# Preparation phase and first layernorm statistics: key-projection centring by transpose, work moved from VectorE to ScalarE, group order changed, early unused matmuls

A Trainium2 kernel in raw Bass, reviewed for correctness before it was run.

## The reference

~~~python
import numpy as np
import jax
import jax.numpy as jnp
def _softmax(x, axis=-1):
    return jax.nn.softmax(x, axis=axis)
def _gelu(x):
    return jax.nn.gelu(x, approximate=True)
def _silu(x):
    return jax.nn.silu(x)
def _sigmoid(x):
    return jax.nn.sigmoid(x)
def _layernorm(x, axis=-1, eps=1e-05):
    m = jnp.mean(x, axis=axis, keepdims=True)
    v = jnp.var(x, axis=axis, keepdims=True)
    return (x - m) / jnp.sqrt(v + eps)
def _scatter_add(tgt, idx, src, axis=0):
    return tgt.at[idx].add(src)
def _segment_sum(src, seg, n):
    return jax.ops.segment_sum(src, seg, n)
kernel_name = 'mk_flamingo_gated_d1_seqx_r4_15c073'
def setup_inputs(seed: int=0):
    np.random.seed(seed)
    _w = jnp.asarray
    def _rec_inputs():
        import jax
        import jax.numpy as jnp
        _rk = jax.random.key(seed)
        x = -0.0003929 + 0.9999 * jax.random.normal(jax.random.fold_in(_rk, 1), (4, 1024, 256), jnp.float32)
        _lenS = 1024 - jax.random.randint(jax.random.fold_in(_rk, 7), (4,), 0, max(1, 1024 // 4) + 1, jnp.int32)
        _lenS2 = 77 - jax.random.randint(jax.random.fold_in(_rk, 8), (4,), 0, max(1, 77 // 4) + 1, jnp.int32)
        _ctx_1024P = jax.random.normal(jax.random.fold_in(_rk, 11), (4, 16, 256), jnp.float32)
        _ctx_1024c = jax.random.dirichlet(jax.random.fold_in(_rk, 511), 0.3 * jnp.ones((16,), jnp.float32), (4, 77))
        _ctx_1024t = jnp.einsum('bsk,bkd->bsd', _ctx_1024c, _ctx_1024P)
        _ctx_1024t = _ctx_1024t * jax.lax.rsqrt(jnp.mean(jnp.square(_ctx_1024t)) + 1e-12) * 0.953939
        ctx_1024 = 2.81802e-05 + 1.00001 * (_ctx_1024t + 0.3 * jax.random.normal(jax.random.fold_in(_rk, 611), (4, 77, 256), jnp.float32))
        fside_1xSxS2_0 = 0.000675642 + 1.00031 * jax.random.normal(jax.random.fold_in(_rk, 12), (1, 1024, 77), jnp.float32)
        _g = jax.random.normal(jax.random.fold_in(_rk, 9001), (2, 1), jnp.float32)
        _g = jnp.sign(_g) * jnp.maximum(jnp.abs(_g), 1.0) + (_g == 0) * 1.0
        g_xattn = _g[0]
        g_ffn = _g[1]
        return (x, ctx_1024, fside_1xSxS2_0, g_xattn, g_ffn)
    x, ctx_1024, fside_1xSxS2_0, g_xattn, g_ffn = _rec_inputs()
    def _L0_xattn_setup():
        import jax, jax.numpy as jnp
        import numpy as np
        import math
        D = 256
        B, S = (8, 512)
        def _proj(x, W1, b1, W2, b2):
            h = jnp.einsum('bsd,od->bso', x, W1) + b1
            return jnp.einsum('bsd,od->bso', h, W2) + b2
        key = jax.random.key(seed)
        ks = jax.random.split(key, 8)
        q = jax.random.normal(ks[0], (B, S, D), dtype=jnp.float32)
        k = jax.random.normal(ks[1], (B, S, D), dtype=jnp.float32)
        v1 = jax.random.normal(ks[2], (B, S, D), dtype=jnp.float32)
        mask = jax.random.normal(ks[3], (1, S, S), dtype=jnp.float32)
        lim = 1.0 / math.sqrt(D)
        W1 = jax.random.uniform(ks[4], (D, D), jnp.float32, -lim, lim)
        b1 = jax.random.uniform(ks[5], (D,), jnp.float32, -lim, lim)
        W2 = jax.random.uniform(ks[6], (D, D), jnp.float32, -lim, lim)
        b2 = jax.random.uniform(ks[7], (D,), jnp.float32, -lim, lim)
        return {'q': q, 'k': k, 'v1': v1, 'mask': mask, 'W1': W1, 'b1': b1, 'W2': W2, 'b2': b2}
    _L0_xattn_all = _L0_xattn_setup()
    _L0_xattn_in = {k: v for k, v in _L0_xattn_all.items() if k in ('W1', 'b1', 'W2', 'b2')}
    del _L0_xattn_all
    def _L0_ffn_setup():
        import jax, jax.numpy as jnp
        import numpy as np
        B, S, DIM, FFN, E = (4, 512, 256, 1024, 8)
        key = jax.random.key(seed)
        k0, k1, k2, k3 = jax.random.split(key, 4)
        scale = 0.02
        return {'hidden_states': jax.random.normal(k0, (B, S, DIM), jnp.float32), 'router_w': jax.random.normal(k1, (DIM, E), jnp.float32) * scale, 'router_b': jnp.zeros((E,), jnp.float32), 'w1': jax.random.normal(k2, (E, DIM, 2 * FFN), jnp.float32) * scale, 'w2': jax.random.normal(k3, (E, FFN, DIM), jnp.float32) * scale}
    _L0_ffn_all = _L0_ffn_setup()
    _L0_ffn_in = {k: v for k, v in _L0_ffn_all.items() if k in ('router_w', 'router_b', 'w1', 'w2')}
    del _L0_ffn_all
    return {'x': x, 'ctx_1024': ctx_1024, 'fside_1xSxS2_0': fside_1xSxS2_0, 'g_xattn': g_xattn, 'g_ffn': g_ffn, 'L0_xattn_W1': _L0_xattn_in['W1'], 'L0_xattn_b1': _L0_xattn_in['b1'], 'L0_xattn_W2': _L0_xattn_in['W2'], 'L0_xattn_b2': _L0_xattn_in['b2'], 'L0_ffn_router_w': _L0_ffn_in['router_w'], 'L0_ffn_router_b': _L0_ffn_in['router_b'], 'L0_ffn_w1': _L0_ffn_in['w1'], 'L0_ffn_w2': _L0_ffn_in['w2']}
def reference(x, ctx_1024, fside_1xSxS2_0, g_xattn, g_ffn, L0_xattn_W1, L0_xattn_b1, L0_xattn_W2, L0_xattn_b2, L0_ffn_router_w, L0_ffn_router_b, L0_ffn_w1, L0_ffn_w2):
    import jax
    import jax.numpy as jnp
    def _L0_xattn_ref(q, k, v1, mask, W1, b1, W2, b2):
        import jax, jax.numpy as jnp
        import numpy as np
        import math
        D = 256
        B, S = (8, 512)
        def _proj(x, W1, b1, W2, b2):
            h = jnp.einsum('bsd,od->bso', x, W1) + b1
            return jnp.einsum('bsd,od->bso', h, W2) + b2
        qp = _proj(q, W1, b1, W2, b2)
        kp = _proj(k, W1, b1, W2, b2)
        scale = 1.0 / math.sqrt(qp.shape[-1])
        qk = jnp.einsum('bqd,bkd->bqk', qp, kp) * scale
        qk = qk + mask
        attn = jax.nn.softmax(qk, axis=-1)
        return jnp.einsum('bqk,bkd->bqd', attn, v1)
    def _L0_ffn_ref(hidden_states, router_w, router_b, w1, w2):
        import jax, jax.numpy as jnp
        import numpy as np
        B, S, DIM, FFN, E = (4, 512, 256, 1024, 8)
        b, s, d = hidden_states.shape
        x = hidden_states.reshape(-1, d)
        logits = x @ router_w + router_b
        route = jax.nn.softmax(logits, axis=1)
        max_prob = jnp.max(route, axis=1, keepdims=True)
        max_ind = jnp.argmax(route, axis=1)
        out = jnp.zeros_like(x)
        num_experts = w1.shape[0]
        for e in range(num_experts):
            h = x @ w1[e]
            a, g = jnp.split(h, 2, axis=1)
            y = jax.nn.silu(a) * g @ w2[e]
            out = jnp.where((max_ind == e)[:, None], y, out)
        out = out * max_prob
        return out.reshape(b, s, d)
    x = x + jnp.tanh(g_xattn[0]) * _L0_xattn_ref(_layernorm(x, axis=-1), ctx_1024, ctx_1024, fside_1xSxS2_0, L0_xattn_W1, L0_xattn_b1, L0_xattn_W2, L0_xattn_b2)
    x = x + jnp.tanh(g_ffn[0]) * _L0_ffn_ref(_layernorm(x, axis=-1), L0_ffn_router_w, L0_ffn_router_b, L0_ffn_w1, L0_ffn_w2)
    return x
_drawn_inputs = setup_inputs
def setup_inputs(seed=0):
    import zlib
    import numpy as np
    out = dict(_drawn_inputs(seed))
    spreads = {'L0_ffn_router_b': (0.0, 0.8)}
    factors = {'L0_xattn_b1': 8.0,
     'L0_xattn_W2': 3.224,
     'L0_xattn_b2': 8.0,
     'L0_ffn_router_w': 8.0,
     'L0_ffn_w1': 8.0,
     'L0_ffn_w2': 8.0}
    for name, (base, spread) in spreads.items():
        noise = np.random.default_rng([zlib.crc32(name.encode()), seed]).standard_normal(out[name].shape)
        drawn = base * np.exp(spread * noise) if base else spread * noise
        out[name] = jnp.asarray(drawn.astype(out[name].dtype))
    for name, factor in factors.items():
        out[name] = (out[name] * factor).astype(out[name].dtype)
    return out
~~~

## The kernel before

This version passed the check below.

Parts that the change does not touch are left out, as marked.

~~~python
from contextlib import ExitStack
import concourse.bass as bass
from concourse import mybir
FP32 = mybir.dt.float32
FP32R = mybir.dt.float32r
I32 = mybir.dt.int32
FP16 = mybir.dt.float16
ALU = mybir.AluOpType
ACT = mybir.ActivationFunctionType
AX = mybir.AxisListType
P = 128
def flamingo_block(nc, x, ctx_kv, mask, g_xattn, g_ffn, w1, b1, w2, b2, router_w, router_b, e_w1, e_w2, out):
    B, S, D = x.shape
    KEYS = ctx_kv.shape[1]
    E, _, F2 = e_w1.shape
    F = F2 // 2
    DC = D // P
    NG = S // P
    N = B * S
    NT = N // P
    KB = B * KEYS
    EPS = 1e-5
    SCALE = float(D) ** -0.5
    XW = D + E
    X0 = 2
    XROW = X0 + XW
    KEPT = X0 + D
    ROW = KEPT + 1
    KW = KEYS + E
    MIN_TILES = 3
    PIECES = 3
    PW = F2
    EW = PIECES * PW
    MAXT = NT + MIN_TILES * (E - 1)
    COLS = MAXT + 2
    HALF = 512
    HC = HALF // P
    PARTS = ((0, NG - 1), (NG - 1, NG))
    ROUNDS = ((0, 3), (3, 6), (6, NG))
    UNUSED = (2, 2, 11)
    FIRST = 4
    SHARED = NG - 2
    HALF_B = B // 2
    RES = 4
    RW = D + 1
    assert N <= 4096 and B % 2 == 0 and D == 256
    assert DC == 2 and F == 2 * HALF and (F // P) * D == PW and D * F2 == DC * P * PW
    x_groups = x.rearrange("b (s p) d -> s p b d", p=P)
    mask_groups = mask.rearrange("a (s p) k -> p (a s) k", p=P)
    out_rows = out.rearrange("b s d -> (b s) d")
    rows = nc.dram_tensor("residual_rows", (N, ROW), FP32).ap()
# ... lines 52 to 55 left out
    with ExitStack() as top:
# ... lines 57 to 59 left out
        def sem(name):
            return top.enter_context(nc.semaphore(name))
# ... lines 62 to 107 left out
        ones = sb1("ones", [P, P], FP16)
        restart = sb1("restart", [P, E, NT], FP16)
        expert_m8 = sb1("expert_m8", [P, E])
        token_v = sb1("token_v", [P, NT], FP16)
        part_iota = sb1("part_iota", [P, 1])
        logit_tmp = sb1("logit_tmp", [P, B, E])
        prep = ExitStack()
        sb0 = buffers(prep, nc.sbuf_tensor)
        ctx_in = sb0("ctx_in", [KEYS, B, D])
        w1_in, w2_in, w1_c, w2_t = (sb0(name, [P, DC, D]) for name in ("w1_in", "w2_in", "w1_c", "w2_t"))
        w1_mean = sb0("w1_mean", [P, 2, DC])
        ctx_t = sb0("ctx_t", [P, DC, KB])
        m_t, m_c = (x_t[:, 1, k].rearrange("p (c d) -> p c d", c=DC) for k in range(2))
        b1_in = sb0("b1_in", [P, DC])
        b2_in = sb0("b2_in", [P, DC])
        bq = sb0("bq", [P, DC])
        bq_wide = sb0("bq_wide", [P, DC, P])
        router_in = sb0("router_in", [P, DC, E])
        mean_of = sb0("mean_of", [P, P])
        gates_in = sb0("gates_in", [P, 2])
        kp_t = sb0("kp_t", [P, DC, KB])
        prep.close()
# ... lines 130 to 190 left out
        piece_loaded = sem("piece_loaded")
        consts_ready = sem("consts_ready")
        tanh_ready = sem("tanh_ready")
        w2t_psum = sem("w2t_psum")
        w2t_ready = sem("w2t_ready")
        ctxt_psum = sem("ctxt_psum")
        ctxt_ready = [sem(f"ctxt_ready{k}") for k in range(DC)]
        router_mean_psum = sem("router_mean_psum")
        router_c_ready = sem("router_c_ready")
        w1c_step = sem("w1c_step")
        m_psum = sem("m_psum")
        mc_psum = sem("mc_psum")
        mc_ready = sem("mc_ready")
        bq_step = sem("bq_step")
        bq_psum = sem("bq_psum")
        kp_psum = sem("kp_psum")
        kp_ready = [sem(f"kp_ready{k}") for k in range(DC)]
        bias_psum = sem("bias_psum")
        keys_psum = sem("keys_psum")
        keys_ready = sem("keys_ready")
        values_ready = sem("values_ready")
        vr_psum = sem("vr_psum")
        vr_ready = sem("vr_ready")
        bn1_ready = sem("bn1_ready")
        mv1_ready = sem("mv1_ready")
        pool_step = sem("pool_step")
        rstd1_ready = sem("rstd1_ready")
        mt_ready = sem("mt_ready")
        bias_ready = sem("bias_ready")
        tab_ready = sem("tab_ready")
        tab_psum = sem("tab_psum")
        rstd2_ready = sem("rstd2_ready")
        mask_c_ready = sem("mask_c_ready")
# ... lines 224 to 267 left out
        hidden_ready = [sem(f"hidden_ready{j}") for j in range(2)]
        ht_psum = [sem(f"ht_psum{j}") for j in range(2)]
        hhi_ready = [sem(f"hhi_ready{j}") for j in range(2)]
        hlo_ready = [sem(f"hlo_ready{j}") for j in range(2)]
        down_psum = [sem(f"down_psum{j}") for j in range(2)]
        out_ready = sem("out_ready")
        scattered = sem("scattered")
        W_CHUNK = PW // 2
        EARLY = 5
        QUARTERS = 4
        QW = PW // QUARTERS
        N_CHUNK = PIECES * PW // W_CHUNK
        block = top.enter_context(nc.Block())
        @block.sync
        def _(sp):
            sp.dma_start(w2_in[:], w2.rearrange("(c p) d -> p c d", p=P)).then_inc(w2_loaded, 16)
            sp.dma_start(ctx_in[:], ctx_kv.rearrange("b k d -> k b d")).then_inc(ctx_loaded, 16)
            sp.dma_start(w1_in[:], w1.rearrange("(c p) d -> p c d", p=P)).then_inc(w1_loaded, 16)
            for g in range(NG):
                sp.dma_start(x_all[:, g, :, X0:KEPT], x_groups[g]).then_inc(x_loaded[g], 16)
            for k in range(PIECES):
                if k:
                    sp.wait_ge(piece_loaded, 16 * k)
                at = staging[:, k * PW:(k + 1) * PW]
                if k < DC:
                    sp.dma_start(at, e_w1_pieces[k]).then_inc(piece_loaded, 16)
                else:
                    sp.dma_start(at.rearrange("p (c n) -> p c n", n=D), e_w2_pieces[0]).then_inc(piece_loaded, 16)
            for g in range(NG):
                sp.wait_ge(rstd2_ready, g + 1)
                sp.dma_start(rows_groups[g, :, :, 0:KEPT], x_all[:, g, :, 0:KEPT]).then_inc(first_stored if g < FIRST else rows_stored, 16)
            sp.wait_ge(gate_ready, 1)
            with nc.allow_non_contiguous_dma(reason="one gate per row"):
                for b in range(B):
                    sp.dma_start(rows_gate[b], gate[:].rearrange("p (s b o) -> p s b o", b=B, o=1)[:, :, b]).then_inc(gate_stored, 16)
            for p in range(PIECES, E * PIECES):
                e, k = divmod(p, PIECES)
                if p == PIECES + 1:
                    sp.wait_ge(gathered, 32)
                sp.wait_ge(w_ready, p + 1 - PIECES)
                sp.wait_ge(piece_loaded, 16 * p)
                at = staging[:, k * PW:(k + 1) * PW]
                if k < DC:
                    sp.dma_start(at, e_w1_pieces[e * DC + k]).then_inc(piece_loaded, 16)
                else:
                    sp.dma_start(at.rearrange("p (c n) -> p c n", n=D), e_w2_pieces[e]).then_inc(piece_loaded, 16)
        @block.gpsimd
        def _(pool):
            step = [0]
            def link(instruction):
                step[0] += 1
                instruction.then_inc(pool_step, 1)
# ... lines 320 to 323 left out
            nc.gpsimd.memset(mean_of[:], 1.0 / D)
            nc.gpsimd.memset(minus_half[:], -0.5).then_inc(consts_ready, 1)
            nc.gpsimd.memset(restart[:], 1.0)
            link(nc.gpsimd.memset(not_before[:], 0.0))
# ... lines 328 to 331 left out
            nc.gpsimd.iota(part_iota[:], [[0, 1]], base=0, channel_multiplier=1, allow_small_or_imprecise_dtypes=True)
            nc.gpsimd.iota(expert_m8[:], [[1, E]], base=-E, channel_multiplier=0, allow_small_or_imprecise_dtypes=True)
            token_of = token_v[:].rearrange("p (g b) -> p g b", b=B)
            for h in range(2):
                nc.gpsimd.iota(token_of[:, :, h * (B // 2):(h + 1) * (B // 2)], [[P, NG], [S, B // 2]],
                               base=h - (1 - h) * (N // 2), channel_multiplier=1,
                               allow_small_or_imprecise_dtypes=True).then_inc(consts_ready, 1)
            def norm1(first_group, end_group):
                n = (end_group - first_group) * B
                at = slice(first_group, end_group)
                pool.wait_ge(mv1_ready, end_group)
                link(nc.gpsimd.tensor_scalar(var_eps1[:, at], mv1[:, at, :, 1], EPS, None, ALU.add))
                nc.gpsimd.tensor_tensor(out=rstd1[:, at], in0=var_eps1[:, at],
                                        in1=minus_half[:, 0:n].rearrange("p (g b) -> p g b", b=B),
                                        op=ALU.pow).then_inc(rstd1_ready, end_group - first_group)
            def mask1(g):
                if g == 0:
                    pool.wait_ge(mask_loaded, 16)
                    pool.wait_ge(bias_ready, 1)
                if g >= 2:
                    pool.wait_ge(masked_ready, g - 1)
                nc.gpsimd.tensor_tensor(out=mask_c[:, g % 2], in0=bias_c[:].rearrange("p (b k) -> p b k", b=B),
                                        in1=mask_in[:, g:g + 1, :].to_broadcast([P, B, KEYS]),
                                        op=ALU.add).then_inc(mask_c_ready, 1)
            def norm2(g):
                r = g % 2
# ... lines 358 to 366 left out
                nc.gpsimd.tensor_tensor(out=logits[:, g * B:(g + 1) * B], in0=logit_tmp[:],
                                        in1=router_b_all[:].unsqueeze(1).to_broadcast([P, B, E]),
                                        op=ALU.add).then_inc(logits_ready, 1)
                nc.gpsimd.tensor_copy(x_all[:, g, :, 1], rstd2[:, g])
                nc.gpsimd.tensor_tensor(out=x_all[:, g, :, 0], in0=mv2[:, r, :, 0], in1=rstd2[:, g],
                                        op=ALU.mult).then_inc(rstd2_ready, 1)
            def low0(c):
                pool.wait_ge(w_hi_ready, c + 1)
                at = slice(c * W_CHUNK, (c + 1) * W_CHUNK)
                lo = nc.gpsimd.tensor_tensor(out=w_lo[:, at], in0=staging[:, at], in1=w_hi[:, at].bitcast(FP32),
                                             op=ALU.subtract)
                if c % 2:
                    lo.then_inc(w_ready, 1)
            for g in range(EARLY - 1):
                norm1(g, g + 1)
            mask1(0)
            mask1(1)
            norm1(EARLY - 1, EARLY)
            for i in range(NG + 2):
                if 2 <= i + 1 < NG:
                    mask1(i + 1)
                if i < NG - EARLY:
                    norm1(EARLY + i, EARLY + i + 1)
                if 0 <= i - 2 < NG:
                    norm2(i - 2)
                if 0 <= i - 1 < N_CHUNK:
                    low0(i - 1)
# ... lines 394 to 396 left out
            nc.gpsimd.iota(col_iota[:], [[1, COLS], [0, B]], base=0, channel_multiplier=0,
                           allow_small_or_imprecise_dtypes=True).then_inc(iotas_ready, 1)
            def gather_rows(t, index):
                pool.indirect_dma_start(x_sorted[:], None, rows, bass.IndirectOffsetOnAxis(ap=index, axis=0),
                                        bounds_check=last_row(t), oob_is_err=False).then_inc(gathered, 16)
# ... lines 402 to 416 left out
            def index_copies(t):
                pool.wait_ge(gathered, t * 16 + 32)
                if not (isinstance(t, int) and t == 1):
                    pool.wait_ge(scattered, t * 16 - 16)
                nc.gpsimd.tensor_copy(idx_now[:, 0:1], idx_gather[:, bass.ds(t + 2, 1)]).then_inc(idx_now_ready, 1)
                nc.gpsimd.tensor_copy(idx_now[:, 1:2], idx_scatter[:, bass.ds(t - 1, 1)]).then_inc(idx_now_ready, 1)
                pool.wait_ge(idx_now_ready, t * 2)
            def scatter(t, tile_rows):
                limit = last_row(t)
                pool.wait_ge(out_ready, t + 2)
                pool.indirect_dma_start(out_rows, bass.IndirectOffsetOnAxis(ap=idx_now[:, 1:2], axis=0), tile_rows[:],
                                        None, bounds_check=limit, oob_is_err=False).then_inc(scattered, 16)
            def low_part(t):
                piece = pool.value_load(tile_piece[:, bass.ds(t, 1)], min_val=0, max_val=E * PIECES - 1)
# ... lines 431 to 451 left out
            pool.wait_ge(scattered, last_tile * 16)
            nc.gpsimd.tensor_copy(idx_now[:, 1:2], idx_scatter[:, bass.ds(last_tile, 1)]).then_inc(idx_now_ready, 1)
            pool.wait_ge(idx_now_ready, last_tile * 2 + 1)
            scatter(last_tile, out_last)
# ... lines 456 to 458 left out
        def _(act):
# ... lines 460 to 462 left out
            act.dma_start(router_in[:], router_w.rearrange("(c p) e -> p c e", p=P)).then_inc(router_loaded, 16)
            act.dma_start(gates_in[:, 0:1], g_xattn.partition_broadcast(P)).then_inc(gates_loaded, 16)
            act.dma_start(gates_in[:, 1:2], g_ffn.partition_broadcast(P)).then_inc(gates_loaded, 16)
            act.dma_start(mask_in[:], mask_groups).then_inc(mask_loaded, 16)
            act.dma_start(router_b_all[:], router_b.partition_broadcast(P)).then_inc(router_b_loaded, 16)
            act.wait_ge(ctxt_psum, 1)
            nc.scalar.copy(ctx_t[:, 0], ps_s[0][:, 0:KB]).then_inc(ctxt_ready[0], 1)
            act.wait_ge(gates_loaded, 32)
            nc.scalar.activation(tanh_g[:], gates_in[:], ACT.Tanh).then_inc(tanh_ready, 1)
            act.wait_ge(m_psum, 1)
            nc.scalar.copy(m_t[:], ps_p[:].rearrange("p (c d) -> p c d", c=DC)).then_inc(mt_ready, 1)
            def copy_xt(g):
                act.wait_ge(xt1_psum, g + 1)
                if g >= 2:
                    act.wait_ge(scores_psum, g - 1)
                for k in range(DC):
                    last = nc.scalar.copy(x_t[:, g % 2, k], ps_xt[k][:])
                last.then_inc(xt1_ready, 1)
            act.wait_ge(kp_psum, 1)
            act.wait_ge(bq_step, 1)
            nc.scalar.activation(kp_t[:, 0], ps_o[0][:, 0:KB], ACT.Identity, bias=bq[:, 0:1]).then_inc(kp_ready[0], 1)
            copy_xt(0)
            act.wait_ge(keys_psum, 1)
            nc.scalar.mul(keys_t[:, 0, :, 0:KEYS], ps_p[:, 0:KB].rearrange("p (b k) -> p b k", b=B), SCALE
                          ).then_inc(keys_ready, 1)
            def high0(c):
                if c % 2 == 0:
                    act.wait_ge(piece_loaded, 16 * (c // 2 + 1))
                at = slice(c * W_CHUNK, (c + 1) * W_CHUNK)
                nc.scalar.copy(w_hi[:, at], staging[:, at]).then_inc(w_hi_ready, 1)
            def copy_pt(g):
                act.wait_ge(pt_psum, g + 1)
                if g >= 2:
                    act.wait_ge(attn_psum, B * (g - 1))
                nc.scalar.copy(probs_t[:, g % 2], ps_p[0:KEYS, :]).then_inc(pt_ready, 1)
            def softmax(g):
                r = g % 2
# ... lines 500 to 516 left out
            def half_stats(g):
# ... lines 518 to 524 left out
                act.wait_ge(mean2_ready, g - SHARED + 1)
                nc.scalar.mul(mean_bias[:, r], mv2[:, r, 0:HALF_B, 0], -SCALE).then_inc(bias2_ready, 1)
                act.wait_ge(bias2_ready, g - SHARED + 1)
                for b in range(HALF_B):
# ... lines 529 to 536 left out
            for part, (first_group, end_group) in enumerate(PARTS):
                at = slice(first_group * B, end_group * B)
                act.wait_ge(centered, part + 1)
                nc.scalar.activation(work_e[:, at], work_b[:, at], ACT.Exp).then_inc(gate_exp, 1)
            act.wait_ge(tab_psum, 1)
            nc.scalar.copy(tables[:], ps_p[0:4, 0:P]).then_inc(tables_ready, 1)
            act.wait_ge(tables_ready, 1)
            last_tile = act.value_load(last_sorted[:, 0:1], min_val=E * MIN_TILES - 1, max_val=MAXT - 1)
# ... lines 545 to 548 left out
            def residual_copy(t):
                act.wait_ge(gathered, t * 16 + 16)
                act.wait_ge(gathered, t * 16 + 16)
                nc.scalar.copy(residual[:, bass.ds((t & (RES - 1)) * RW, RW)], x_sorted[:, X0:ROW]).then_inc(res_ready, 1)
            def gate_half(t, j, start):
                act.wait_ge(up_psum[j], t + 1)
# ... lines 555 to 564 left out
            def tile(t, start):
# ... lines 566 to 573 left out
                with act.If(piece > 0):
# ... lines 575 to 578 left out
                    act.wait_ge(piece_loaded, (piece + 1) * 16)
                    nc.scalar.copy(w_hi[:, bass.ds(slot + src, PW)], staging[:, bass.ds(src, PW)]).then_inc(w_hi_ready, 1)
                h_high(t, 1, start)
            tile(0, True)
            with act.Fori(1, total) as t:
                tile(t, False)
        @block.vector
        def _(dve):
            def stats1(g):
                dve.wait_ge(x_loaded[g], 16)
                for b in range(B):
                    last = nc.vector.bn_stats(bn1[:, g, b], x_all[:, g, b, X0:KEPT])
                last.then_inc(bn1_ready, 1)
                dve.wait_ge(bn1_ready, g + 1)
                for b in range(B):
                    last = nc.vector.bn_aggr(mv1[:, g, b], bn1[:, g, b])
                last.then_inc(mv1_ready, 1)
            dve.wait_ge(w2t_psum, 1)
            nc.vector.tensor_copy(w2_t[:], ps_o[0][:].rearrange("p (c d) -> p c d", c=DC)).then_inc(w2t_ready, 1)
            dve.wait_ge(w1_loaded, 16)
            nc.vector.tensor_reduce(w1_mean[:, 0], w1_in[:], AX.X, ALU.add).then_inc(w1c_step, 1)
            dve.wait_ge(w1c_step, 1)
            nc.vector.tensor_scalar(w1_mean[:, 1], w1_mean[:, 0], 1.0 / D, None, ALU.mult).then_inc(w1c_step, 1)
            dve.wait_ge(w1c_step, 2)
            nc.vector.tensor_tensor(out=w1_c[:], in0=w1_in[:], in1=w1_mean[:, 1].unsqueeze(2).to_broadcast([P, DC, D]),
                                    op=ALU.subtract).then_inc(w1c_step, 1)
            dve.wait_ge(ctxt_psum, 1)
            nc.vector.tensor_copy(ctx_t[:, 1], ps_s[1][:, 0:KB]).then_inc(ctxt_ready[1], 1)
            dve.wait_ge(router_mean_psum, 1)
            nc.vector.tensor_tensor(out=router_c[:], in0=router_in[:],
                                    in1=ps_xt[0][:, 0:E].unsqueeze(1).to_broadcast([P, DC, E]),
                                    op=ALU.subtract).then_inc(router_c_ready, 1)
            dve.wait_ge(router_c_ready, 1)
            nc.vector.tensor_copy(keys_t[:, :, :, KEYS:KW],
                                  router_c[:].unsqueeze(2).to_broadcast([P, DC, B, E])).then_inc(keys_ready, 1)
            stats1(0)
            stats1(1)
            dve.wait_ge(bq_psum, 1)
            nc.vector.tensor_tensor(out=bq[:], in0=ps_l[:, E:E + DC], in1=b2_in[:], op=ALU.add).then_inc(bq_step, 1)
            dve.wait_ge(bq_step, 1)
            nc.vector.tensor_copy(bq_wide[:], bq[:].unsqueeze(2).to_broadcast([P, DC, P])).then_inc(bq_step, 1)
            stats1(2)
            dve.wait_ge(kp_psum, 1)
            nc.vector.tensor_scalar(kp_t[:, 1], ps_s[0][:, 0:KB], bq[:, 1:2], None, ALU.add).then_inc(kp_ready[1], 1)
            dve.wait_ge(tanh_ready, 1)
            dve.wait_ge(ctx_loaded, 16)
            nc.vector.tensor_scalar(values[:, :, 0:D], ctx_in[:], tanh_g[0:KEYS, 0:1], None, ALU.mult
                                    ).then_inc(values_ready, 1)
            dve.wait_ge(mc_psum, 1)
            nc.vector.tensor_copy(m_c[:], ps_o[1][:].rearrange("p (c d) -> p c d", c=DC)).then_inc(mc_ready, 1)
            stats1(3)
            dve.wait_ge(keys_psum, 1)
            nc.vector.tensor_scalar(keys_t[:, 1, :, 0:KEYS], ps_o[1][:, 0:KB].rearrange("p (b k) -> p b k", b=B), SCALE,
                                    None, ALU.mult).then_inc(keys_ready, 1)
            dve.wait_ge(bias_psum, 1)
            nc.vector.tensor_scalar(bias_c[:], ps_s[1][:, 0:KB], SCALE, None, ALU.mult).then_inc(bias_ready, 1)
            stats1(4)
            def router_values():
                dve.wait_ge(vr_psum, 1)
                nc.vector.tensor_scalar(values[:, :, D:XW], ps_l[0:KEYS, 16:16 + B * E].rearrange("p (b e) -> p b e", b=B),
                                        tanh_g[0:KEYS, 0:1], None, ALU.mult).then_inc(vr_ready, 1)
            def mask_and_max(g):
                r = g % 2
                scored = ps_s[r][:, 0:B * KW].rearrange("p (b k) -> p b k", b=B)
                dve.wait_ge(scores_psum, g + 1)
                dve.wait_ge(mask_c_ready, g + 1)
                if g >= 2:
                    dve.wait_ge(probs_ready, g - 1)
                dve.wait_ge(rstd1_ready, g + 1)
                for b in range(B):
                    last = nc.vector.scalar_tensor_tensor(out=masked[:, r, b], in0=scored[:, b, 0:KEYS],
                                                          scalar=rstd1[:, g, b:b + 1], in1=mask_c[:, r, b],
                                                          op0=ALU.mult, op1=ALU.add)
                last.then_inc(masked_ready, 1)
                nc.vector.tensor_copy(x_all[:, g, :, KEPT:XROW], scored[:, :, KEYS:KW]).then_inc(x_logits_ready, 1)
                dve.wait_ge(masked_ready, g + 1)
                nc.vector.tensor_reduce(neg_max[:, r], masked[:, r], AX.X, ALU.max, negate=True).then_inc(max_ready, 1)
            def invert_sums(g):
                r = g % 2
# ... lines 658 to 660 left out
            def add_attention(g):
                r = g % 2
                dve.wait_ge(x_logits_ready, g + 1)
                for b in range(B):
                    dve.wait_ge(attn_psum, B * g + b + 1)
                    nc.vector.scalar_tensor_tensor(out=x_all[:, g, b, X0:XROW], in0=attended[B * g + b][:, 0:XW],
                                                   scalar=prob_inv[:, r, b:b + 1], in1=x_all[:, g, b, X0:XROW],
                                                   op0=ALU.mult, op1=ALU.add).then_inc(x1_ready, 1)
            def stats2(g):
                r = g % 2
# ... lines 671 to 692 left out
            step = [0]
            def link(instruction):
                step[0] += 1
                instruction.then_inc(route_step, 1)
                dve.wait_ge(route_step, step[0])
            dve.wait_ge(consts_ready, 4)
            for part, (first_group, end_group) in enumerate(PARTS):
                at = slice(first_group * B, end_group * B)
                n = (end_group - first_group) * B
                dve.wait_ge(logits_ready, end_group)
                link(nc.vector.tensor_reduce(best[:, at], logits[:, at], AX.X, ALU.max))
                nc.vector.tensor_tensor(out=work_b[:, at], in0=logits[:, at],
                                        in1=best[:, at].unsqueeze(2).to_broadcast([P, n, E]),
                                        op=ALU.subtract).then_inc(centered, 1)
                dve.wait_ge(centered, part + 1)
                link(nc.vector.scalar_tensor_tensor(out=work_a[:, at], in0=work_b[:, at], scalar=0.0,
# ... lines 709 to 717 left out
            link(nc.vector.reciprocal(recip[:], best[:]))
            nc.vector.tensor_scalar(gate[:], recip[:], tanh_g[:, 1:2], None, ALU.mult).then_inc(gate_ready, 1)
            nc.vector.memset(bounds[:, 0:1], 0.0)
            cum_et = cum[:].rearrange("p (e t) -> p e t", t=NT)
# ... lines 722 to 744 left out
            for r, (first_group, end_group) in enumerate(ROUNDS):
# ... lines 746 to 756 left out
                nc.vector.tensor_tensor(out=col_hot[:, at], in0=col_hot[:, at], in1=of_token(token_v[:], COLS),
                                        op=ALU.mult).then_inc(hot_ready, 1)
            dve.wait_ge(lists_step, 1)
            link(nc.vector.tensor_scalar(past_hole[:], ps_s[0][:, 0:COLS], 0.0, None, ALU.is_gt))
            nc.vector.scalar_tensor_tensor(out=idx_gather[:], in0=ps_s[0][:, 0:COLS], scalar=float(N // 2),
                                           in1=past_hole[:], op0=ALU.add, op1=ALU.subtract).then_inc(lists_ready, 1)
            nc.vector.tensor_scalar(empty[:], ps_s[0][:, 0:COLS], 0.0, float(N), ALU.is_equal, ALU.mult
                                    ).then_inc(lists_ready, 1)
            dve.wait_ge(lists_ready, 2)
            nc.vector.tensor_tensor(out=idx_scatter[:], in0=idx_gather[:], in1=empty[:], op=ALU.add).then_inc(lists_ready, 1)
            link(nc.vector.tensor_scalar(tab_w[:, 0], bounds[:, 0:E], part_iota[:], None, ALU.is_le))
            link(nc.vector.tensor_tensor(out=tab_w[:, 1], in0=tab_w[:, 0], in1=bounds[:, 0:E], op=ALU.mult))
# ... lines 769 to 777 left out
            nc.vector.scalar_tensor_tensor(out=tab[:, 2:3], in0=tab_k[:, 2:3], scalar=float(E * PIECES),
                                           in1=tab_k[:, 2:3], op0=ALU.is_lt, op1=ALU.mult).then_inc(tab_ready, 1)
            def norm(t):
                dve.wait_ge(gathered, t * 16 + 16)
                if not (isinstance(t, int) and t == 0):
                    dve.wait_ge(xt_psum, t)
                nc.vector.tensor_scalar(x_norm[:], x_sorted[:, X0:KEPT], x_sorted[:, 1:2], x_sorted[:, 0:1],
                                        ALU.mult, ALU.subtract).then_inc(xnorm_ready, 1)
            def x_low(t):
                dve.wait_ge(xhi_ready, t + 1)
                nc.vector.tensor_tensor(out=xt_lo[:], in0=px[:, 0:D].rearrange("p (k n) -> p k n", k=DC),
                                        in1=xt_hi[:].bitcast(FP32), op=ALU.subtract).then_inc(xlo_ready, 1)
            def multiply(t, j, start):
                dve.wait_ge(silu_ready[j], t + 1)
# ... lines 792 to 795 left out
            def h_low(t, j):
                dve.wait_ge(hhi_ready[j], t + 1)
                nc.vector.tensor_tensor(out=ht_lo[:, j], in0=ph[j][:], in1=ht_hi[:, j].bitcast(FP32),
                                        op=ALU.subtract).then_inc(hlo_ready[j], 1)
            def finish(t, tile_rows, down_rows):
                if tile_rows is out_tile and not (isinstance(t, int) and t == 0):
                    dve.wait_ge(scattered, t * 16)
                dve.wait_ge(down_psum[1], t + 2)
                nc.vector.scalar_tensor_tensor(out=tile_rows[:], in0=down_rows[:, 0:D], scalar=residual[:, bass.ds((t & (RES - 1)) * RW + D, 1)],
                                               in1=residual[:, bass.ds((t & (RES - 1)) * RW, D)], op0=ALU.mult,
                                               op1=ALU.add).then_inc(out_ready, 1)
            def tile(t, start):
                multiply(t, 0, start)
# ... lines 809 to 827 left out
        def _(pe):
            mm = nc.tensor.matmul
            def transpose_tokens(g):
                pe.wait_ge(x_loaded[g], 16)
                if g:
                    pe.wait_ge(xt1_ready, g)
                for k in range(DC):
                    for b in range(B):
                        last = nc.tensor.transpose(ps_xt[k][:, b * P:(b + 1) * P], x_all[:, g, b, X0 + k * P:X0 + (k + 1) * P],
                                                   ident[:])
                last.then_inc(xt1_psum, 1)
            pe.wait_ge(consts_ready, 1)
            pe.wait_ge(w2_loaded, 16)
            for k in range(DC):
                for oc in range(DC):
                    last = nc.tensor.transpose(ps_o[0][:, k * D + oc * P:k * D + (oc + 1) * P],
                                               w2_in[:, oc, k * P:(k + 1) * P], ident[:])
            last.then_inc(w2t_psum, 1)
            pe.wait_ge(ctx_loaded, 16)
            for dc in range(DC):
                for b in range(B):
                    last = nc.tensor.transpose(ps_s[dc][:, b * KEYS:(b + 1) * KEYS], ctx_in[:, b, dc * P:(dc + 1) * P],
                                               ident[0:KEYS, 0:KEYS])
            last.then_inc(ctxt_psum, 1)
            pe.wait_ge(router_loaded, 16)
            pe.wait_ge(consts_ready, 2)
            for k in range(DC):
                last = mm(ps_xt[0][:, 0:E], mean_of[:], router_in[:, k], start=k == 0, stop=k == DC - 1)
            last.then_inc(router_mean_psum, 1)
            pe.wait_ge(w2t_ready, 1)
            pe.wait_ge(w1_loaded, 16)
            for dc in range(DC):
                for k in range(DC):
                    last = mm(ps_p[:, dc * D:(dc + 1) * D], w1_in[:, k, dc * P:(dc + 1) * P], w2_t[:, k], start=k == 0,
                              stop=k == DC - 1)
            last.then_inc(m_psum, 1)
            pe.wait_ge(b_loaded, 32)
            for oc in range(DC):
                for k in range(DC):
                    last = mm(ps_l[:, E + oc:E + oc + 1], w2_t[:, k, oc * P:(oc + 1) * P], b1_in[:, k:k + 1],
                              start=k == 0, stop=k == DC - 1)
            last.then_inc(bq_psum, 1)
            for k in range(DC):
                pe.wait_ge(ctxt_ready[k], 1)
            pe.wait_ge(mt_ready, 1)
            for oc in range(DC):
                for k in range(DC):
                    last = mm((ps_o[0], ps_s[0])[oc][:, 0:KB], m_t[:, k, oc * P:(oc + 1) * P], ctx_t[:, k], start=k == 0,
                              stop=k == DC - 1)
            last.then_inc(kp_psum, 1)
            pe.wait_ge(w1c_step, 3)
            for oc in range(DC):
                for k in range(DC):
                    last = mm(ps_o[1][:, oc * D:(oc + 1) * D], w2_t[:, k, oc * P:(oc + 1) * P], w1_c[:, k], start=k == 0,
                              stop=k == DC - 1)
            last.then_inc(mc_psum, 1)
            pe.wait_ge(router_c_ready, 1)
            transpose_tokens(0)
            for k in range(DC):
                pe.wait_ge(kp_ready[k], 1)
            pe.wait_ge(mc_ready, 1)
            for dc in range(DC):
                for k in range(DC):
                    last = mm((ps_p, ps_o[1])[dc][:, 0:KB], m_c[:, k, dc * P:(dc + 1) * P], kp_t[:, k], start=k == 0,
                              stop=k == DC - 1)
            last.then_inc(keys_psum, 1)
            pe.wait_ge(bq_step, 2)
            for k in range(DC):
                last = mm(ps_s[1][:, 0:KB], bq_wide[:, k], kp_t[:, k], start=k == 0, stop=k == DC - 1)
            last.then_inc(bias_psum, 1)
            def transpose_probs(g):
                pe.wait_ge(probs_ready, g + 1)
                if g:
                    pe.wait_ge(pt_ready, g)
                for b in range(B):
# ... lines 903 to 914 left out
            def attend(g):
                pe.wait_ge(pt_ready, g + 1)
                for b in range(B):
                    if 3 <= B * g + b < NT - 1:
                        pe.wait_ge(x1_ready, B * g + b - 2)
                    mm(attended[B * g + b][:, 0:XW], probs_t[:, g % 2, b * P:(b + 1) * P], values[:, b], start=True,
                       stop=True).then_inc(attn_psum, 1)
            def router_by_keys():
                for b in range(B):
# ... lines 924 to 926 left out
                last.then_inc(vr_psum, 1)
            pe.wait_ge(keys_ready, 3)
            for i in range(NG + 2):
                if i == 1:
                    pe.wait_ge(bias_ready, 1)
                if i < NG:
                    scores(i)
# ... lines 934 to 937 left out
                if i == 2:
                    pe.wait_ge(values_ready, 1)
                    pe.wait_ge(vr_ready, 1)
                if 0 <= i - 1 < NG:
# ... lines 942 to 947 left out
            mm(ps_xt[1][:, 0:E * NT], ones[:], hot, start=True, stop=True)
            mm(ps_xt[0][:, 0:E * NT], not_before[:], hot, start=True, stop=True).then_inc(ranks_psum, 1)
            for r, (first_group, end_group) in enumerate(ROUNDS):
                if r == 0:
# ... lines 952 to 961 left out
            pe.wait_ge(tab_ready, 1)
            nc.tensor.transpose(ps_p[0:4, 0:P], tab[:], ident[:]).then_inc(tab_psum, 1)
            def transpose_x(t):
                pe.wait_ge(xnorm_ready, t + 1)
# ... lines 966 to 1038 left out
_INS = ['x', 'ctx_1024', 'fside_1xSxS2_0', 'g_xattn', 'g_ffn', 'L0_xattn_W1', 'L0_xattn_b1', 'L0_xattn_W2',
        'L0_xattn_b2', 'L0_ffn_router_w', 'L0_ffn_router_b', 'L0_ffn_w1', 'L0_ffn_w2']
def kernel(**inputs):
# ... lines 1042 to 1046 left out
    for name in _INS:
        a = np.ascontiguousarray(inputs[name])
        arrays[f"in_{name}"] = a
        args.append(nc.dram_tensor(f"in_{name}", a.shape, mybir.dt.from_np(a.dtype), kind="ExternalInput").ap())
    x = inputs["x"]
    args.append(nc.dram_tensor("out_0", x.shape, mybir.dt.from_np(np.dtype("float32")), kind="ExternalOutput").ap())
# ... lines 1053 to 1056 left out
~~~

## The change

The change shortens the path to the first attention scores. The centred projection `m_c` is no longer a second product with a centred W1: the finished `m_t` is transposed on TensorE and its row means are subtracted on VectorE. ScalarE takes over `values`, the second half of the keys, `bias_c` and the variance of token group 1 (a summing Copy, then a summing Square into unused staging space). GpSimd normalises the groups in `X_ORDER`, and a few unused matmuls run early to keep TensorE busy.

~~~diff
--- before.py
+++ after.py
@@ -37,8 +37,9 @@
     HC = HALF // P
     PARTS = ((0, NG - 1), (NG - 1, NG))
     ROUNDS = ((0, 3), (3, 6), (6, NG))
     UNUSED = (2, 2, 11)
+    UNUSED_EARLY = 8
     FIRST = 4
     SHARED = NG - 2
     HALF_B = B // 2
     RES = 4
@@ -113,10 +114,13 @@
         logit_tmp = sb1("logit_tmp", [P, B, E])
         prep = ExitStack()
         sb0 = buffers(prep, nc.sbuf_tensor)
         ctx_in = sb0("ctx_in", [KEYS, B, D])
-        w1_in, w2_in, w1_c, w2_t = (sb0(name, [P, DC, D]) for name in ("w1_in", "w2_in", "w1_c", "w2_t"))
-        w1_mean = sb0("w1_mean", [P, 2, DC])
+        w1_in, w2_in, w2_t = (sb0(name, [P, DC, D]) for name in ("w1_in", "w2_in", "w2_t"))
+        m_mean = sb0("m_mean", [P, 2, DC])
+        x_seen = staging[:, DC * PW:DC * PW + B * D].rearrange("p (b d) -> p b d", b=B)
+        x_sum = sb0("x_sum", [P, 2, B])
+        x_square = sb0("x_square", [P, B])
         ctx_t = sb0("ctx_t", [P, DC, KB])
         m_t, m_c = (x_t[:, 1, k].rearrange("p (c d) -> p c d", c=DC) for k in range(2))
         b1_in = sb0("b1_in", [P, DC])
         b2_in = sb0("b2_in", [P, DC])
@@ -196,9 +200,10 @@
         ctxt_psum = sem("ctxt_psum")
         ctxt_ready = [sem(f"ctxt_ready{k}") for k in range(DC)]
         router_mean_psum = sem("router_mean_psum")
         router_c_ready = sem("router_c_ready")
-        w1c_step = sem("w1c_step")
+        mean_step = sem("mean_step")
+        x_sum_step = sem("x_sum_step")
         m_psum = sem("m_psum")
         mc_psum = sem("mc_psum")
         mc_ready = sem("mc_ready")
         bq_step = sem("bq_step")
@@ -210,8 +215,9 @@
         keys_ready = sem("keys_ready")
         values_ready = sem("values_ready")
         vr_psum = sem("vr_psum")
         vr_ready = sem("vr_ready")
+        square_ready = sem("square_ready")
         bn1_ready = sem("bn1_ready")
         mv1_ready = sem("mv1_ready")
         pool_step = sem("pool_step")
         rstd1_ready = sem("rstd1_ready")
@@ -273,8 +279,9 @@
         out_ready = sem("out_ready")
         scattered = sem("scattered")
         W_CHUNK = PW // 2
         EARLY = 5
+        X_ORDER = (0, 2, 3, 1, 4, 5, 6, 7)
         QUARTERS = 4
         QW = PW // QUARTERS
         N_CHUNK = PIECES * PW // W_CHUNK
         block = top.enter_context(nc.Block())
@@ -287,8 +294,10 @@
                 sp.dma_start(x_all[:, g, :, X0:KEPT], x_groups[g]).then_inc(x_loaded[g], 16)
             for k in range(PIECES):
                 if k:
                     sp.wait_ge(piece_loaded, 16 * k)
+                if k == DC:
+                    sp.wait_ge(square_ready, 1)
                 at = staging[:, k * PW:(k + 1) * PW]
                 if k < DC:
                     sp.dma_start(at, e_w1_pieces[k]).then_inc(piece_loaded, 16)
                 else:
@@ -338,10 +347,14 @@
                                allow_small_or_imprecise_dtypes=True).then_inc(consts_ready, 1)
             def norm1(first_group, end_group):
                 n = (end_group - first_group) * B
                 at = slice(first_group, end_group)
-                pool.wait_ge(mv1_ready, end_group)
-                link(nc.gpsimd.tensor_scalar(var_eps1[:, at], mv1[:, at, :, 1], EPS, None, ALU.add))
+                if first_group == 1:
+                    pool.wait_ge(square_ready, 1)
+                    link(nc.gpsimd.tensor_scalar(var_eps1[:, 1], x_square[:], 1.0 / D, EPS, ALU.mult, ALU.add))
+                else:
+                    pool.wait_ge(mv1_ready, end_group if end_group == 1 else end_group - 1)
+                    link(nc.gpsimd.tensor_scalar(var_eps1[:, at], mv1[:, at, :, 1], EPS, None, ALU.add))
                 nc.gpsimd.tensor_tensor(out=rstd1[:, at], in0=var_eps1[:, at],
                                         in1=minus_half[:, 0:n].rearrange("p (g b) -> p g b", b=B),
                                         op=ALU.pow).then_inc(rstd1_ready, end_group - first_group)
             def mask1(g):
@@ -376,13 +389,14 @@
                 lo = nc.gpsimd.tensor_tensor(out=w_lo[:, at], in0=staging[:, at], in1=w_hi[:, at].bitcast(FP32),
                                              op=ALU.subtract)
                 if c % 2:
                     lo.then_inc(w_ready, 1)
-            for g in range(EARLY - 1):
+            for g in X_ORDER[:3]:
                 norm1(g, g + 1)
             mask1(0)
             mask1(1)
-            norm1(EARLY - 1, EARLY)
+            for g in X_ORDER[3:EARLY]:
+                norm1(g, g + 1)
             for i in range(NG + 2):
                 if 2 <= i + 1 < NG:
                     mask1(i + 1)
                 if i < NG - EARLY:
@@ -468,10 +482,17 @@
             act.wait_ge(ctxt_psum, 1)
             nc.scalar.copy(ctx_t[:, 0], ps_s[0][:, 0:KB]).then_inc(ctxt_ready[0], 1)
             act.wait_ge(gates_loaded, 32)
             nc.scalar.activation(tanh_g[:], gates_in[:], ACT.Tanh).then_inc(tanh_ready, 1)
+            act.wait_ge(ctx_loaded, 16)
+            act.wait_ge(tanh_ready, 1)
+            nc.scalar.activation(values[:, :, 0:D], ctx_in[:], ACT.Copy, scale=tanh_g[0:KEYS, 0:1]).then_inc(values_ready, 1)
             act.wait_ge(m_psum, 1)
             nc.scalar.copy(m_t[:], ps_p[:].rearrange("p (c d) -> p c d", c=DC)).then_inc(mt_ready, 1)
+            act.wait_ge(x_loaded[1], 16)
+            for b in range(B):
+                last = nc.scalar.activation(x_seen[:, b], x_all[:, 1, b, X0:KEPT], ACT.Copy, accum_out=x_sum[:, 0, b:b + 1])
+            last.then_inc(x_sum_step, 1)
             def copy_xt(g):
                 act.wait_ge(xt1_psum, g + 1)
                 if g >= 2:
                     act.wait_ge(scores_psum, g - 1)
@@ -481,11 +502,21 @@
             act.wait_ge(kp_psum, 1)
             act.wait_ge(bq_step, 1)
             nc.scalar.activation(kp_t[:, 0], ps_o[0][:, 0:KB], ACT.Identity, bias=bq[:, 0:1]).then_inc(kp_ready[0], 1)
             copy_xt(0)
-            act.wait_ge(keys_psum, 1)
-            nc.scalar.mul(keys_t[:, 0, :, 0:KEYS], ps_p[:, 0:KB].rearrange("p (b k) -> p b k", b=B), SCALE
-                          ).then_inc(keys_ready, 1)
+            for dc in range(DC):
+                act.wait_ge(keys_psum, dc + 1)
+                nc.scalar.mul(keys_t[:, dc, :, 0:KEYS],
+                              (ps_p, ps_o[1])[dc][:, 0:KB].rearrange("p (b k) -> p b k", b=B), SCALE).then_inc(keys_ready, 1)
+            act.wait_ge(bias_psum, 1)
+            nc.scalar.mul(bias_c[:], ps_s[1][:, 0:KB], SCALE).then_inc(bias_ready, 1)
+            act.wait_ge(x_sum_step, 1)
+            nc.scalar.mul(x_sum[:, 1], x_sum[:, 0], -1.0 / D).then_inc(x_sum_step, 1)
+            act.wait_ge(x_sum_step, 2)
+            for b in range(B):
+                last = nc.scalar.activation(x_seen[:, b], x_all[:, 1, b, X0:KEPT], ACT.Square, bias=x_sum[:, 1, b:b + 1],
+                                            accum_out=x_square[:, b:b + 1])
+            last.then_inc(square_ready, 1)
             def high0(c):
                 if c % 2 == 0:
                     act.wait_ge(piece_loaded, 16 * (c // 2 + 1))
                 at = slice(c * W_CHUNK, (c + 1) * W_CHUNK)
@@ -584,25 +615,19 @@
                 tile(t, False)
         @block.vector
         def _(dve):
             def stats1(g):
+                n = g + 1 if g < 1 else g
                 dve.wait_ge(x_loaded[g], 16)
                 for b in range(B):
                     last = nc.vector.bn_stats(bn1[:, g, b], x_all[:, g, b, X0:KEPT])
                 last.then_inc(bn1_ready, 1)
-                dve.wait_ge(bn1_ready, g + 1)
+                dve.wait_ge(bn1_ready, n)
                 for b in range(B):
                     last = nc.vector.bn_aggr(mv1[:, g, b], bn1[:, g, b])
                 last.then_inc(mv1_ready, 1)
             dve.wait_ge(w2t_psum, 1)
             nc.vector.tensor_copy(w2_t[:], ps_o[0][:].rearrange("p (c d) -> p c d", c=DC)).then_inc(w2t_ready, 1)
-            dve.wait_ge(w1_loaded, 16)
-            nc.vector.tensor_reduce(w1_mean[:, 0], w1_in[:], AX.X, ALU.add).then_inc(w1c_step, 1)
-            dve.wait_ge(w1c_step, 1)
-            nc.vector.tensor_scalar(w1_mean[:, 1], w1_mean[:, 0], 1.0 / D, None, ALU.mult).then_inc(w1c_step, 1)
-            dve.wait_ge(w1c_step, 2)
-            nc.vector.tensor_tensor(out=w1_c[:], in0=w1_in[:], in1=w1_mean[:, 1].unsqueeze(2).to_broadcast([P, DC, D]),
-                                    op=ALU.subtract).then_inc(w1c_step, 1)
             dve.wait_ge(ctxt_psum, 1)
             nc.vector.tensor_copy(ctx_t[:, 1], ps_s[1][:, 0:KB]).then_inc(ctxt_ready[1], 1)
             dve.wait_ge(router_mean_psum, 1)
             nc.vector.tensor_tensor(out=router_c[:], in0=router_in[:],
@@ -611,28 +636,24 @@
             dve.wait_ge(router_c_ready, 1)
             nc.vector.tensor_copy(keys_t[:, :, :, KEYS:KW],
                                   router_c[:].unsqueeze(2).to_broadcast([P, DC, B, E])).then_inc(keys_ready, 1)
             stats1(0)
-            stats1(1)
             dve.wait_ge(bq_psum, 1)
             nc.vector.tensor_tensor(out=bq[:], in0=ps_l[:, E:E + DC], in1=b2_in[:], op=ALU.add).then_inc(bq_step, 1)
             dve.wait_ge(bq_step, 1)
             nc.vector.tensor_copy(bq_wide[:], bq[:].unsqueeze(2).to_broadcast([P, DC, P])).then_inc(bq_step, 1)
-            stats1(2)
+            dve.wait_ge(mc_psum, 1)
+            m_wide = ps_o[1][:].rearrange("p (c d) -> p c d", c=DC)
+            nc.vector.tensor_reduce(m_mean[:, 0], m_wide, AX.X, ALU.add).then_inc(mean_step, 1)
+            dve.wait_ge(mean_step, 1)
+            nc.vector.tensor_scalar(m_mean[:, 1], m_mean[:, 0], 1.0 / D, None, ALU.mult).then_inc(mean_step, 1)
+            dve.wait_ge(mean_step, 2)
+            nc.vector.tensor_tensor(out=m_c[:], in0=m_wide, in1=m_mean[:, 1].unsqueeze(2).to_broadcast([P, DC, D]),
+                                    op=ALU.subtract).then_inc(mc_ready, 1)
             dve.wait_ge(kp_psum, 1)
             nc.vector.tensor_scalar(kp_t[:, 1], ps_s[0][:, 0:KB], bq[:, 1:2], None, ALU.add).then_inc(kp_ready[1], 1)
-            dve.wait_ge(tanh_ready, 1)
-            dve.wait_ge(ctx_loaded, 16)
-            nc.vector.tensor_scalar(values[:, :, 0:D], ctx_in[:], tanh_g[0:KEYS, 0:1], None, ALU.mult
-                                    ).then_inc(values_ready, 1)
-            dve.wait_ge(mc_psum, 1)
-            nc.vector.tensor_copy(m_c[:], ps_o[1][:].rearrange("p (c d) -> p c d", c=DC)).then_inc(mc_ready, 1)
+            stats1(2)
             stats1(3)
-            dve.wait_ge(keys_psum, 1)
-            nc.vector.tensor_scalar(keys_t[:, 1, :, 0:KEYS], ps_o[1][:, 0:KB].rearrange("p (b k) -> p b k", b=B), SCALE,
-                                    None, ALU.mult).then_inc(keys_ready, 1)
-            dve.wait_ge(bias_psum, 1)
-            nc.vector.tensor_scalar(bias_c[:], ps_s[1][:, 0:KB], SCALE, None, ALU.mult).then_inc(bias_ready, 1)
             stats1(4)
             def router_values():
                 dve.wait_ge(vr_psum, 1)
                 nc.vector.tensor_scalar(values[:, :, D:XW], ps_l[0:KEYS, 16:16 + B * E].rearrange("p (b e) -> p b e", b=B),
@@ -643,9 +664,9 @@
                 dve.wait_ge(scores_psum, g + 1)
                 dve.wait_ge(mask_c_ready, g + 1)
                 if g >= 2:
                     dve.wait_ge(probs_ready, g - 1)
-                dve.wait_ge(rstd1_ready, g + 1)
+                dve.wait_ge(rstd1_ready, X_ORDER.index(g) + 1)
                 for b in range(B):
                     last = nc.vector.scalar_tensor_tensor(out=masked[:, r, b], in0=scored[:, b, 0:KEYS],
                                                           scalar=rstd1[:, g, b:b + 1], in1=mask_c[:, r, b],
                                                           op0=ALU.mult, op1=ALU.add)
@@ -836,14 +857,17 @@
                         last = nc.tensor.transpose(ps_xt[k][:, b * P:(b + 1) * P], x_all[:, g, b, X0 + k * P:X0 + (k + 1) * P],
                                                    ident[:])
                 last.then_inc(xt1_psum, 1)
             pe.wait_ge(consts_ready, 1)
+            for _ in range(UNUSED_EARLY):
+                mm(ps_o[1][:, 0:P], ident[:], ident[:], start=True, stop=True)
             pe.wait_ge(w2_loaded, 16)
             for k in range(DC):
                 for oc in range(DC):
                     last = nc.tensor.transpose(ps_o[0][:, k * D + oc * P:k * D + (oc + 1) * P],
                                                w2_in[:, oc, k * P:(k + 1) * P], ident[:])
             last.then_inc(w2t_psum, 1)
+            mm(ps_o[1][:, 0:P], ident[:], ident[:], start=True, stop=True)
             pe.wait_ge(ctx_loaded, 16)
             for dc in range(DC):
                 for b in range(B):
                     last = nc.tensor.transpose(ps_s[dc][:, b * KEYS:(b + 1) * KEYS], ctx_in[:, b, dc * P:(dc + 1) * P],
@@ -866,22 +890,21 @@
                 for k in range(DC):
                     last = mm(ps_l[:, E + oc:E + oc + 1], w2_t[:, k, oc * P:(oc + 1) * P], b1_in[:, k:k + 1],
                               start=k == 0, stop=k == DC - 1)
             last.then_inc(bq_psum, 1)
+            pe.wait_ge(mt_ready, 1)
+            for oc in range(DC):
+                for dc in range(DC):
+                    last = nc.tensor.transpose(ps_o[1][:, oc * D + dc * P:oc * D + (dc + 1) * P],
+                                               m_t[:, dc, oc * P:(oc + 1) * P], ident[:])
+            last.then_inc(mc_psum, 1)
             for k in range(DC):
                 pe.wait_ge(ctxt_ready[k], 1)
-            pe.wait_ge(mt_ready, 1)
             for oc in range(DC):
                 for k in range(DC):
                     last = mm((ps_o[0], ps_s[0])[oc][:, 0:KB], m_t[:, k, oc * P:(oc + 1) * P], ctx_t[:, k], start=k == 0,
                               stop=k == DC - 1)
             last.then_inc(kp_psum, 1)
-            pe.wait_ge(w1c_step, 3)
-            for oc in range(DC):
-                for k in range(DC):
-                    last = mm(ps_o[1][:, oc * D:(oc + 1) * D], w2_t[:, k, oc * P:(oc + 1) * P], w1_c[:, k], start=k == 0,
-                              stop=k == DC - 1)
-            last.then_inc(mc_psum, 1)
             pe.wait_ge(router_c_ready, 1)
             transpose_tokens(0)
             for k in range(DC):
                 pe.wait_ge(kp_ready[k], 1)
@@ -889,9 +912,9 @@
             for dc in range(DC):
                 for k in range(DC):
                     last = mm((ps_p, ps_o[1])[dc][:, 0:KB], m_c[:, k, dc * P:(dc + 1) * P], kp_t[:, k], start=k == 0,
                               stop=k == DC - 1)
-            last.then_inc(keys_psum, 1)
+                last.then_inc(keys_psum, 1)
             pe.wait_ge(bq_step, 2)
             for k in range(DC):
                 last = mm(ps_s[1][:, 0:KB], bq_wide[:, k], kp_t[:, k], start=k == 0, stop=k == DC - 1)
             last.then_inc(bias_psum, 1)
~~~

## The check

The check is the build for the chip, then a run in the instruction-level simulator with its race detector on. The run must end, and the outputs must be finite and agree with the reference within bounds. The ways it can end:

A. it passes
B. a data race: two accesses to the same memory (SBUF, PSUM or DRAM) that nothing orders, a PSUM bank conflict among them
C. a semaphore race: a wait that different increments can meet, or an increment or clear that is not ordered with a wait and can change what the wait sees
D. deadlock or hang: instructions wait on each other for ever, whether the build finds the cycle, the simulator stops, or the run times out
E. NaN or inf turns up in an output or on the way
F. wrong values: finite, but they differ from the reference by more than the check allows
G. a read of memory that was never written or still holds another tile's data, or an access out of bounds
H. the build refuses the kernel: no space, an operand or instruction that the hardware rules do not allow, or a check of the builder such as low-precision accumulation
I. the chip stops the program with an error

## The review, before the run

**Algebra of `m_c`.** `m_t[p, dc, o]` holds A[o, dc·128+p], with A = W2·W1. Each transpose puts block (dc, oc) at column `oc * D + dc * P` of `ps_o[1]`, so the bank holds A[oc·128+p, d]. The reduction over the last axis, `1.0 / D` and the subtraction centre each row over d. That equals W2 times the row-centred W1, up to fp32 rounding. `mean_step` gets 2 increments, with waits at 1 and 2. The subtraction has only one PSUM input.

**PSUM banks.**
- `ps_o[1]`: the unused matmuls and the transposes share one engine, with no reader between them. VectorE reads after `mc_psum`, and the keys matmul writes after `mc_ready`. ScalarE reads after `keys_psum` 2, and the next writes follow `pe.wait_ge(keys_ready, 3)`.
- `ps_p`: the first keys matmul follows `mt_ready`. ScalarE reads it at `keys_psum` 1 while TensorE is in other banks.
- `ps_s[1]`: ScalarE reads it after `bias_psum`. `scores(1)` waits for `bias_ready`.

**Counts.**
- `keys_ready`: one from VectorE plus two from ScalarE is 3, as waited.
- `bn1_ready`/`mv1_ready`: the order 0, 2, 3, 4, 5… gives 1, 2, 3, 4, 5. `n = g + 1 if g < 1 else g` and `end_group - 1` match.
- `rstd1_ready`: the order 0, 2, 3, 1, 4… makes group 1 need 4, group 2 need 2 and group 4 need 5, which `X_ORDER.index(g) + 1` gives.
- `x_sum_step`: two increments, with waits at 1 and 2. `square_ready`: one increment, two waiters.

**Staging reuse.** `x_seen` covers staging columns 4096 to 5119, inside piece 2 only. The Square overwrites the Copy output after both `x_sum_step` waits. The piece 2 load follows `sp.wait_ge(square_ready, 1)`, and all x loads were issued before it. ScalarE needs no staged piece before that signal, so there is no cycle.

**Waits removed from VectorE.**
- `tanh_g` in `router_values`: ScalarE waits on `tanh_ready` itself before `values`, then signals `mt_ready`. TensorE waits on that before it can raise `vr_psum`. The order holds transitively.
- `x_all[:, 1]`: VectorE no longer waits on `x_loaded[1]`, and ScalarE now reads the group that `add_attention(1)` rewrites. The chain `square_ready` → `norm1(1)` → `rstd1_ready` ≥ 4 → `mask_and_max(1)` covers both the load and the reads.
- `x_t[:, 1]` holds `m_t` and `m_c`. `copy_xt(1)` waits for `xt1_psum` 2, after the keys matmuls in TensorE order.

**Deadlock.** GpSimd needs stats of groups 2 and 3 before `mask1(0)`. VectorE reaches those after `kp_psum`, which does not depend on the mask. ScalarE reaches `square_ready` through `keys_psum` and `bias_psum`, and neither needs GpSimd beyond the constants.

**Uninitialised reads.** `mv1[:, 1]` and `bn1[:, 1]` are now never written. The visible use of `mv1` is the variance in `norm1`, which skips group 1. The mean is folded into the centred keys, so no other reader is expected.

**Numerics.** Sum of squared deviations times `1.0 / D` plus EPS is the two-pass variance. `values` and the biases are the same products on another engine.

**Operand rules.** Copy takes an AP scale and an immediate bias. Square takes an AP bias. The accumulator outputs are [P, 1]. The new buffers are smaller than the removed `w1_c`.

**Least trusted place.** The `prep` buffers are reused after `prep.close()`. Dropping `w1_c` moves `ctx_t` and later buffers down about 2 KiB, and GpSimd now reads `x_square` there after `mask1(1)`. The buffers placed on top are not shown. If the early `w_hi` chunks lie there, `x_square` at about 10.3 KB falls in chunk 2. That chunk is probably written after `softmax(1)`, which already implies `rstd1_ready` 4. A VectorE buffer written in group 0 at that offset would race. This is unlikely.

Chances: A 83%, B 6%, C 1%, D 2%, E 1%, F 2%, G 1%, H 4%, I 0%.

Forecast: A

## The result

The version passed the check. It also gave the right result on a Trainium2 chip.

## Which parts matter

Each of these was run through the same check:

- the change without its part at lines 380 to 487 (from `for g in range(EARLY - 1):`) of the kernel before: deadlocked ("DeadlockException: Deadlock detected! / simulate(): machine quiescent with 22 timeline(s) still parked — deadlock: /   core 0 I-1111: parked on SemWait { wait: SyncWait { sync_type: semaphore, id: 157, ant_name: Some("scores_psum"), wait_mode: sem_ge_imm, wait_value: Some(1), wait_reg: None }, receive_overhead_ns: 11 }")
- the change without its part at lines 615 to 840 (from `stats1(1)`) of the kernel before: read memory that it had not written, or went out of bounds ("RuntimeError: Attempt to read data for sbuf tensor mv1 (id: 28) accessed memory that's uninitialized")

## Why

**Statistics out of group order.** VectorE now runs `stats1(0)`, then `stats1(2)`, `stats1(3)`, `stats1(4)`, so group 2 raises `mv1_ready` to 2 and group 4 raises it to 4. GpSimd waits for `end_group if end_group == 1 else end_group - 1`, which is 1, 2, 3 and 4 for groups 0, 2, 3 and 4. Inside `stats1`, `n = g + 1 if g < 1 else g` follows the same count. Had `bn1_ready` still been awaited at `g + 1`, `stats1(2)` would wait for 3 with 2 delivered. The next increment stands later on VectorE itself, so the engine would hang (not run).

The second run bears on this point. With the old VectorE code back, `stats1(1)` included, and the new GpSimd counts kept, the simulator stopped on a read of uninitialised `mv1`. The counts name the likely reader. `norm1(2, 3)` waits for `mv1_ready` at 2, and `stats1(1)` already supplies that, while `mv1[:, 2]` is still unwritten. The message does not name the instruction.

**Group 1 on ScalarE.** GpSimd reads `x_square` after `pool.wait_ge(square_ready, 1)`. The two passes on ScalarE are separated by `x_sum_step` at 1 and 2. `norm1(1, 2)` is the fourth in `X_ORDER`, and VectorE waits for `X_ORDER.index(g) + 1`, which is 4 for group 1. The old `g + 1` is 2, which is met before `norm1(1, 2)` runs; `mask1(1)` also stands before `norm1(1, 2)`, so the wait on `mask_c_ready` would not cover it, and VectorE could read `rstd1[:, 1]` too early (not run). The same chain orders ScalarE's reads of `x_all[:, 1]` before `add_attention(1)` rewrites them.

**Borrowed staging space.** `x_seen` occupies the first `B * D` columns of piece 2. The load of that piece follows `if k == DC:` / `sp.wait_ge(square_ready, 1)`. Without that wait, only `piece_loaded` at 32 would precede the load, and that says nothing about ScalarE's writes (not run). ScalarE's visible waits for staged pieces, in `high0` and later in `tile`, come after it has raised `square_ready`, so no cycle forms there.

**Keys and `ps_o[1]`.** TensorE raises `keys_psum` once per `dc`, and ScalarE waits for `dc + 1`. `keys_ready` gets one increment from VectorE and two from ScalarE, and TensorE waits for 3 before the loop that calls `scores(i)`.

The first run shows the dependence. With the old ScalarE code only 2 increments reach `keys_ready`. TensorE's `pe.wait_ge(keys_ready, 3)` stands before `scores(0)`. VectorE's wait for `scores_psum` at 1 stands in `mask_and_max(0)`, after its last visible keys work. So VectorE waits for TensorE, and TensorE waits for an increment that ScalarE's code no longer contains. GpSimd would also stop at `norm1(1, 2)`, because nothing raises `square_ready`. The report shows one of 22 parked timelines. ScalarE's `copy_xt(2)` waits for the same value, but first for `xt1_psum` at 3, and before its stop TensorE visibly runs `transpose_tokens(0)` alone, so VectorE is the likelier owner.

`ps_o[1]` passes from the transposes to VectorE by `mc_psum`, to the keys product by `mc_ready`, and to ScalarE by `keys_psum` at 2. While VectorE centres, TensorE writes `ps_o[0]`, `ps_s[0]` and `ps_xt`. ScalarE frees `ps_s[1]` by `bias_ready`, which TensorE awaits at `i == 1`.

**Numbers.** Transposing `m_t` gives rows over the input dimension, so subtracting the mean of each row replaces centring W1 first. The group 1 variance is the mean of squared deviations, plus EPS. The passing check covers both.

**Not settled.** Both runs removed large parts, so they show that the counts belong together, not that each wait is needed alone. The memory later laid over the `prep` buffers is in lines left out; the passing check, with its race detector, and the chip run are the evidence for it.

## On a chip

The Trainium skill's page "PSUM — Partial Sum Buffer" says that two engines in one bank and 32-partition quadrant at the same time raise an error and can give wrong data, so a handover such as `ps_o[1]` passing between TensorE, VectorE and ScalarE must hold at the chip's own timing too. The waits in the code order it, and the chip run gave the right result; nothing shown says how many chip runs were made.

## The review in hindsight

The forecast was right, and the counting decided it. "`bn1_ready`/`mv1_ready`: the order 0, 2, 3, 4, 5… gives 1, 2, 3, 4, 5" is the very match that the second run breaks, and "one from VectorE plus two from ScalarE is 3" is one that the first run breaks. The transitive chain given for `x_all[:, 1]` also holds: it follows a wait that VectorE lost and finds what replaced it.

The weakest step is the last one. "`x_square` at about 10.3 KB falls in chunk 2" places a buffer relative to ones whose allocation is not visible, and the remark that the chunk is "probably written after `softmax(1)`" stays a guess. It was marked as such, and the runs with parts left out do not test it.

## What to carry to other kernels

When work is taken out of an ordered series, or the series is reordered, recount every wait on its semaphore as a position in the new order and not as the item's index. A stale count can be met by the wrong item, and the reader can then see memory never written, which is the likely course of the second run. When increments move to another engine, add up the semaphore's total again. In the first run, ScalarE left with its old increments, `keys_ready` among them, stopped the machine.
